# A change to a kernel

A Trainium2 kernel in Tile for eight cores. Each change is traced through the code before it is run; then its result is given, and at the end why.

## The inputs

From the reference program:

~~~python
kernel_name = 'mk_xattn_seq_d2_seqx_r4_47969e'
~~~

The reference program's inputs, by name, type and shape, before any split over the cores:

~~~text
x: bfloat16 [8, 256, 320]
ctx_768: bfloat16 [8, 77, 192]
L0_xattn_Wq: bfloat16 [320, 320]
L0_xattn_Wk: bfloat16 [192, 320]
L0_xattn_Wv: bfloat16 [192, 320]
L0_xattn_Wq_ca: bfloat16 [4, 320]
L0_xattn_Wk_ca: bfloat16 [192, 320]
L0_xattn_Wv_ca: bfloat16 [192, 320]
L0_xattn_Wout: bfloat16 [320, 320]
L0_xattn_b_out: bfloat16 [320]
L1_xattn_Wq: bfloat16 [320, 320]
L1_xattn_Wk: bfloat16 [192, 320]
L1_xattn_Wv: bfloat16 [192, 320]
L1_xattn_Wo: bfloat16 [320, 320]
L1_xattn_bo: bfloat16 [320]
~~~

## The kernel

This version passes the check below. Parts that the changes do not touch are left out, as marked.

~~~python
import math
import ml_dtypes
import numpy as np
from concourse import masks, mybir
from concourse.engine_type import EngineType
from concourse.libnrt import PhysicalAddress, get_dma_mask_from_physical, logical_to_physical_core_id
BF = mybir.dt.bfloat16
F32 = mybir.dt.float32
U32 = mybir.dt.uint32
# ... lines 10 to 16 stand in the diff
C_M8, C_SEL, C_MROW, C_S4, C_RS, C_W = 0, 24, 29, 30, 34, 290
def _consts():
    c = np.zeros((128, C_W), np.float32)
    p = np.arange(128)
    for k in range(3):
        for h in range(8):
            c[:, C_M8 + 8 * k + h] = ((128 * k + p) // 40 == h) & (128 * k + p < 320)
    for r in range(5):
        c[:, C_SEL + r] = p % 32 == r
    c[:, C_MROW] = p % 32 == 8
    for g in range(4):
        c[32 * g + 4, C_S4 + g] = 1.0
    for j in range(2):
        for g in range(4):
            for t in range(4):
                c[73 + t, C_RS + 128 * j + 32 * g + 4 * j + t] = 1.0
    idx = np.linspace(0, 191, 256).astype(np.int64)
    e = np.zeros((128, 2, 256), np.float32)
    for q in range(256):
        e[idx[q] % 128, idx[q] // 128, q] = 1.0
    return c.astype(ml_dtypes.bfloat16), e.astype(ml_dtypes.bfloat16)
def kernel(tc, ins, outs):
    nc = tc.nc
    out = outs[0]
    PE, ACT, DVE, POOL, SP = nc.tensor, nc.scalar, nc.vector, nc.gpsimd, nc.sync
    cnp, enp = _consts()
    cdram = nc.inline_tensor(cnp, name="kconst")
# ... lines 44 to 50 stand in the diff
            return sb.tile(shape, dt, name=name)
        def tM(name, shape):
            return pM.tile(shape, F32, name=name, tag="M")
        def tA(name, shape):
            return pA.tile(shape, F32, name=name, tag="A")
        def tT(name, shape):
            return pT.tile(shape, BF, name=name, tag="T")
        xq = S([128, 2, 384], "xq")
        ctxn = S([77, 192], "ctxn")
        cst = S([128, C_W], "cst")
        idt = S([128, 128], "idt")
        ex = S([128, 2, 256], "ex")
        wqca = S([4, 384], "wqca")
        wq, wout = S([128, 3, 384], "wq"), S([128, 3, 384], "wout")
# ... lines 65 to 67 left out
        wkca, wvca = S([96, 2, 384], "wkca"), S([96, 2, 384], "wvca")
        w2 = S([33, 384], "w2")
        bo33 = S([33, 320], "bo33")
        warm = S([128, 256], "warm")
        DVE.memset(warm[:], 0.0)
        DVE.memset(xq[:, :, 320:384], 0.0)
        DVE.memset(wqca[:, 320:384], 0.0)
        masks.make_identity(nc, idt[:])
        def zero(eng, ap):
            eng.memset(ap.bitcast(U32), 0)
        zero(POOL, wq[64:128, 2, 0:320])
        zero(POOL, wq[:, :, 320:384])
        POOL.memset(wkca[:, :, 320:384], 0.0)
        zero(POOL, wout[64:128, 2, 0:320])
        POOL.memset(wout[:, :, 320:384], 0.0)
        POOL.memset(wvca[:, :, 320:384], 0.0)
        POOL.memset(w2[32:33, 320:384], 0.0)
# ... lines 85 to 92 stand in the diff
            def ld320(eng, t, name):
                eng.dma_start(out=t[:, 0:2, 0:320], in_=ins[name][0:256, :].rearrange("(c p) d -> p c d", p=128))
                eng.dma_start(out=t[0:64, 2, 0:320], in_=ins[name][256:320, :])
            def ld192(eng, t, name):
                eng.dma_start(out=t[:, :, 0:320], in_=ins[name].rearrange("(c p) d -> p c d", p=96))
            ld320(SP, wq, "L0_xattn_Wq")
            ld192(SP, wk, "L0_xattn_Wk")
            ld192(SP, wkca, "L0_xattn_Wk_ca")
            ld192(SP, wv, "L0_xattn_Wv")
            ld320(SP, wout, "L0_xattn_Wout")
            ld192(SP, wvca, "L0_xattn_Wv_ca")
            SP.dma_start(out=w2[32:33, 0:320], in_=ins["L0_xattn_b_out"][:].unsqueeze(0))
            SP.dma_start(out=ex[:], in_=edram[:, :, :])
            ld192(SP, wk1, "L1_xattn_Wk")
            ld320(SP, wq1, "L1_xattn_Wq")
            ld192(SP, wv1, "L1_xattn_Wv")
# ... lines 109 to 115 stand in the diff
        v0x = S([73, 8, 41], "v0x")
        g2blk = S([128, 3, 8, 32], "g2blk")
        xg = S([128, 2, 8, 33], "xg")
        wk1p = S([96, 2, 20, 32], "wk1p")
        wq1p = S([128, 3, 20, 32], "wq1p")
        v1x = S([77, 20, 17], "v1x")
        m1pad = S([128, 2, 128], "m1pad")
        hsn = S([128, 2, 384], "hsn")
        on = S([128, 2, 384], "on")
        p2t = S([33, 256], "p2t")
        k1m = S([128, 4, 77], "k1m")
        every = S([128, 2, 7, 320], "every")
        xt = S([128, 3, 256], "xt")
        u = S([128, 256], "u")
        ca1a = S([128, 2, 192], "ca1a")
        ctxt = S([96, 2, 77], "ctxt")
        wqt = S([128, 3, 320], "wqt")
        g2s = S([128, 3, 32], "g2s")
        k0p = S([128, 4, 73], "k0p")
        k1p = S([128, 5, 77], "k1p")
        q0t = S([128, 2, 4, 128], "q0t")
        ca2A, ca2B = S([128, 2, 128], "ca2A"), S([128, 2, 64], "ca2B")
        ecA, ecB = S([128, 4, 2, 2, 128], "ecA"), S([128, 4, 2, 2, 64], "ecB")
        mt0, mt1 = S([128, 2, 128], "mt0"), S([128, 2, 128], "mt1")
        e0 = S([73, 2, 2, 4, 128], "e0")
        hst = S([128, 3, 2, 128], "hst")
        x1t = S([128, 3, 2, 128], "x1t")
        q1t = S([128, 2, 5, 128], "q1t")
        e1 = S([77, 2, 4, 5, 128], "e1")
        ot = S([128, 3, 2, 128], "ot")
        fin = S([128, 2, 320], "fin")
# ... lines 147 to 152 stand in the diff
        zero(POOL, m0pad[:])
# ... lines 154 to 166 stand in the diff
                    out=wqcablk[:, c, :].rearrange("p (g w) -> p g w", g=4)[:, :, 0:8].rearrange("p g (j t) -> p g j t", j=2),
                    in0=T["pwc"][:, c, :].unsqueeze(1).unsqueeze(1).to_broadcast([128, 4, 2, 4]),
                    in1=cst[:, C_M8 + 8 * c:C_M8 + 8 * c + 8].rearrange("p (g j) -> p g j", j=2).unsqueeze(3).to_broadcast([128, 4, 2, 4]),
                    op=OP.mult)
        def ptw(co):
            if co == 0:
                T["ptw"] = tT("ptw", [128, 3, 320])
            for ci in range(3):
                n = 128 if ci < 2 else 64
                PE.transpose(T["ptw"][:, co, 128 * ci:128 * ci + n], wq[0:n, ci, 128 * co:128 * co + 128], idt[0:n, 0:n])
        def pc1():
            T["pc1"] = [tM("pc1", [128, 2, 256]) for _ in range(4)]
            for j in range(2):
                for g in range(4):
                    PE.matmul(T["pc1"][g][:, j, :], lhsT=ca1a[32 * g:32 * g + 32, j, 0:128], rhs=u[32 * g:32 * g + 32, :],
                              start=True, stop=True, tile_position=(32 * g, 0))
        def redA(g):
            DVE.tensor_reduce(out=mpad[:, 0:2, 32 * g + 8], in_=T["pc1"][g][:], axis=AX.X, op=OP.max, negate=True)
        def pc1b(g):
            T["pc1b", g] = tM("pc1b", [128, 256])
            for j in range(2):
# ... lines 188 to 208 stand in the diff
                              rhs=ca[32 * g:32 * g + 32, :, :], start=True, stop=True, tile_position=(32 * g, 0))
# ... lines 210 to 230 stand in the diff
                for k in range(2):
                    PE.matmul(T["pk0"][:, c, :], lhsT=wkp[:, k, 2 * c:2 * c + 2, :], rhs=ctxt[:, k, 0:73], start=k == 0, stop=k == 1)
        def pq0(t, cs):
            if cs[0] == 0:
                T["pq0", t] = tA("pq0", [128, 4, 128])
# ... lines 236 to 251 stand in the diff
                    out=g2blk[0:r, c, h0:h0 + n, :],
                    in0=g2s[0:r, c, :].unsqueeze(1).to_broadcast([r, n, 32]),
                    in1=cst[0:r, C_M8 + 8 * c + h0:C_M8 + 8 * c + h0 + n].unsqueeze(2).to_broadcast([r, n, 32]),
                    op=OP.mult)
        def pxg(kt):
            T["pxg", kt] = tA("pxg", [128, 8, 32])
            for c in range(3):
                PE.matmul(T["pxg", kt][:], lhsT=xt[:, c, 128 * kt:128 * kt + 128], rhs=g2blk[:, c], start=c == 0, stop=c == 2)
        def pv0():
            T["pv0"] = tA("pv0", [73, 320])
            for k in range(2):
                PE.matmul(T["pv0"][:], lhsT=ctxt[:, k, 0:73], rhs=wv[:, k, :], start=k == 0, stop=k == 1)
        def ps0(t):
            T["ps0", t] = [tM("ps0", [128, 4, 73]) for _ in range(2)]
            for c in range(4):
                for j in range(2):
                    PE.matmul(T["ps0", t][j][:, c, :], lhsT=q0t[64 * j:64 * j + 64, t, c, :], rhs=k0p[64 * j:64 * j + 64, c, :],
                              start=True, stop=True, tile_position=(64 * j, 0))
        def red0(t, j):
            DVE.tensor_reduce(out=m0pad[:, t, 32 * j:32 * j + 4], in_=T["ps0", t][j][:], axis=AX.X, op=OP.max, negate=True)
# ... lines 272 to 277 stand in the diff
            ps = T["pe0", t] = [tM("pe0", [73, 4, 128]) for _ in range(2)]
            for c in range(4):
                for j in range(2):
                    PE.matmul(ps[j][:, c, :], lhsT=k0p[64 * j:64 * j + 64, c, :], rhs=q0t[64 * j:64 * j + 64, t, c, :],
                              start=c == 0, stop=False, tile_position=(64 * j, 0))
        def pe0m(t):
            ps = T["pe0", t]
            for c in range(4):
                for j in range(2):
                    PE.matmul(ps[j][:, c, :], lhsT=cst[32 * j:32 * j + 32, C_SEL + c:C_SEL + c + 1].to_broadcast([32, 73]),
                              rhs=mt0[32 * j:32 * j + 32, t, :], start=False, stop=c == 3, tile_position=(32 * j, 0))
        def exp0(t, j):
            ACT.activation(out=e0[:, t, j], in_=T["pe0", t][j][:], func=AF.Exp)
        def po0(t):
            po = T["po0", t] = tA("po0", [128, 8, 41])
            for j in range(2):
                for c in range(4):
                    PE.matmul(po[:, 2 * c + j, :], lhsT=e0[:, t, j, c, :], rhs=v0x[:, 2 * c + j, :], start=True, stop=True)
        def nrm0(t):
            r0 = S([128, 8], f"r0_{t}", F32)
            DVE.reciprocal(r0[:], T["po0", t][:, :, 40])
            DVE.tensor_tensor(out=hsn[:, t, 0:320].rearrange("p (h d) -> p h d", h=8), in0=T["po0", t][:, :, 0:40],
                              in1=r0[:].unsqueeze(2).to_broadcast([128, 8, 40]), op=OP.mult)
        def pth(t):
            T["pth"] = tT("pth", [128, 3, 128])
# ... lines 303 to 309 stand in the diff
            for h in range(8):
                for kt in range(2):
                    PE.matmul(T["poz", s][:, h, :], lhsT=ec[:, h // 2, kt, h % 2, :], rhs=xg[:, kt, h, :], start=kt == 0, stop=kt == 1)
        def sm_a(s):
            n = 128 if s == 0 else 64
            po = T["poz", s]
            rz = S([n, 8], f"rz{s}", F32)
            DVE.reciprocal(rz[:], po[:, :, 32])
            tm = S([n, 8, 32], f"tm{s}", F32)
            DVE.tensor_tensor(out=tm[:], in0=po[:, :, 0:32], in1=rz[:].unsqueeze(2).to_broadcast([n, 8, 32]), op=OP.mult)
            s2 = S([n, 32], f"s2{s}", F32)
            DVE.tensor_reduce(out=s2[:], in_=tm[:].rearrange("p h j -> p j h"), axis=AX.X, op=OP.add)
            m2 = S([n, 8], f"m2{s}", F32)
            s2v = s2[:].rearrange("p (h t) -> p h t", t=4)
            DVE.tensor_reduce(out=m2[:], in_=s2v, axis=AX.X, op=OP.max)
            DVE.tensor_tensor(out=s2v, in0=s2v, in1=m2[:].unsqueeze(2).to_broadcast([n, 8, 4]), op=OP.subtract)
            T["e2", s] = S([n, 8, 4], f"e2{s}", F32)
            T["s2v", s] = s2v
        def sm_e(s):
            ACT.activation(out=T["e2", s][:], in_=T["s2v", s], func=AF.Exp)
        def sm_b(s):
            n = 128 if s == 0 else 64
            d2 = S([n, 8], f"d2{s}", F32)
            e2 = T["e2", s]
            DVE.tensor_reduce(out=d2[:], in_=e2[:], axis=AX.X, op=OP.add)
            DVE.reciprocal(d2[:], d2[:])
# ... lines 336 to 345 stand in the diff
                for k in range(2):
                    PE.matmul(T["pk1"][:, g, :], lhsT=wk1p[:, k, 4 * g:4 * g + 4, :], rhs=ctxt[:, k, :], start=k == 0, stop=k == 1)
        def pv1():
            T["pv1"] = tA("pv1", [77, 320])
            for k in range(2):
                PE.matmul(T["pv1"][:], lhsT=ctxt[:, k, :], rhs=wv1[:, k, :], start=k == 0, stop=k == 1)
        def pp2(t):
            p = T["pp2"] = tA("pp2", [32, 128])
            PE.matmul(p[:], lhsT=T["p2", 0][:], rhs=ex[:, 0, 128 * t:128 * t + 128], start=True, stop=t == 0)
            if t == 1:
# ... lines 356 to 371 stand in the diff
            pq = T["pq1", t] = [tA("pq1", [128, 3, 128]) for _ in range(2)]
            for g in range(5):
                for k in range(3):
                    PE.matmul(pq[g // 3][:, g % 3, :], lhsT=wq1p[:, k, 4 * g:4 * g + 4, :], rhs=x1t[:, k, t, :], start=k == 0, stop=k == 2)
        def q1c(t):
            ACT.copy(out=q1t[:, t, 0:3, :], in_=T["pq1", t][0][:])
            DVE.tensor_copy(out=q1t[:, t, 3:5, :], in_=T["pq1", t][1][:, 0:2, :])
        def ps1(t, gs):
            for g in gs:
                T["ps1", t, g] = tM("ps1", [128, 5, 77])
            for c in range(5):
                for g in gs:
                    PE.matmul(T["ps1", t, g][:, c, :], lhsT=q1t[32 * g:32 * g + 32, t, c, :], rhs=k1p[32 * g:32 * g + 32, c, :],
                              start=True, stop=True, tile_position=(32 * g, 0))
        def red1(t, g):
            DVE.tensor_reduce(out=m1pad[:, t, 32 * g:32 * g + 5], in_=T["ps1", t, g][:], axis=AX.X, op=OP.max, negate=True)
        def pe1(t, g):
            tl = T["pe1", t, g] = tM("pe1", [77, 4, 128])
            for c in range(4):
                PE.matmul(tl[:, c, :], lhsT=k1p[32 * g:32 * g + 32, c, :], rhs=q1t[32 * g:32 * g + 32, t, c, :],
                          start=c == 0, stop=False, tile_position=(32 * g, 0))
            for c in range(4):
                PE.matmul(tl[:, c, :], lhsT=cst[32 * g:32 * g + 32, C_SEL + c:C_SEL + c + 1].to_broadcast([32, 77]),
                          rhs=mt1[32 * g:32 * g + 32, t, :], start=False, stop=c == 3, tile_position=(32 * g, 0))
        def exp1(t, g):
            ACT.activation(out=e1[:, t, g, 0:4, :], in_=T["pe1", t, g][:], func=AF.Exp)
        def pez(t):
            tz = T["pez", t] = tA("pe1z", [77, 4, 128])
            for g in range(4):
                PE.matmul(tz[:, g, :], lhsT=k1m[:, g, :], rhs=q1t[:, t, 4, :], start=g == 0, stop=False)
        def pezm(t):
            for g in range(4):
                PE.matmul(T["pez", t][:, g, :], lhsT=cst[:, C_S4 + g:C_S4 + g + 1].to_broadcast([128, 77]), rhs=mt1[:, t, :], start=False, stop=g == 3)
        def expz(t):
            ACT.activation(out=e1[:, t, :, 4, :], in_=T["pez", t][:], func=AF.Exp)
        def po1(t, gs):
            if gs[0] == 0:
                T["po1", t] = tA("po1", [128, 16, 17])
            for g in gs:
                for c in range(4):
                    PE.matmul(T["po1", t][:, 4 * c + g, :], lhsT=e1[:, t, g, c, :], rhs=v1x[:, 4 * c + g, :], start=True, stop=True)
        def po1z(t):
            T["po1z", t] = tA("po1z", [128, 4, 17])
            for g in range(4):
                PE.matmul(T["po1z", t][:, g, :], lhsT=e1[:, t, g, 4, :], rhs=v1x[:, 16 + g, :], start=True, stop=True)
        def nrm1(t):
            r1 = S([128, 16], f"r1_{t}", F32)
            DVE.reciprocal(r1[:], T["po1", t][:, :, 16])
            DVE.tensor_tensor(out=on[:, t, 0:256].rearrange("p (h d) -> p h d", h=16), in0=T["po1", t][:, :, 0:16],
                              in1=r1[:].unsqueeze(2).to_broadcast([128, 16, 16]), op=OP.mult)
        def nrm1z(t):
            r1 = S([128, 4], f"r1z_{t}", F32)
            DVE.reciprocal(r1[:], T["po1z", t][:, :, 16])
            DVE.tensor_tensor(out=on[:, t, 256:320].rearrange("p (h d) -> p h d", h=4), in0=T["po1z", t][:, :, 0:16],
                              in1=r1[:].unsqueeze(2).to_broadcast([128, 4, 16]), op=OP.mult)
        def pto(t):
            T["pto", t] = tT("pto", [128, 2, 128])
            for c in range(2):
                PE.transpose(T["pto", t][:, c, :], on[:, t, 128 * c:128 * c + 128], idt[:])
            DVE.tensor_copy(out=ot[:, 0:2, t, :], in_=T["pto", t][:])
        def ptoz(t):
            T["ptoz", t] = tT("ptoz", [128, 128])
            PE.transpose(T["ptoz", t][:], on[:, t, 256:384], idt[:])
            DVE.tensor_copy(out=ot[:, 2, t, :], in_=T["ptoz", t][:])
        def pf(t):
            p = T["pf", t] = tA("pf", [128, 320])
            PE.matmul(p[:], lhsT=p2t[:, 128 * t:128 * t + 128], rhs=bo33[:], start=True, stop=False)
            for c in range(3):
                n = 128 if c < 2 else 64
                PE.matmul(p[:, 128 * c:128 * c + n], lhsT=x1t[:, c, t, :], rhs=idt[:, 0:n], start=False, stop=False)
        def pfo(t, ks):
            for k in ks:
                PE.matmul(T["pf", t][:], lhsT=ot[:, k, t, :], rhs=wo1[:, k, :], start=False, stop=k == 2)
# ... lines 445 to 633 stand in the diff
            for t in range(2):
                recv = cc.sems[t]
                for arm in tc.SwitchCoreId([EngineType.Pool], n=128):
                    r = arm.logical % 8
                    base = arm.logical - r
                    if r == 0:
                        tot = 0
                        for s in range(1, 8):
                            src = logical_to_physical_core_id(base + s, arm.node_id_4)
                            tot += bin(get_dma_mask_from_physical(src, int(arm))).count("1")
# ... lines 644 to 651 left out
        for t in range(2):
            SP.dma_start(out=od[t, :, 0, :], in_=fin[:, t, :])
            SP.dma_start(out=od[t, :, 1:8, :], in_=every[:, t])
~~~

## The check

Each version is built for the chip and then run in the instruction-level simulator with its race detector on. The run must end, and the outputs must be finite and agree with the reference within bounds. A version can fail by a data race, a semaphore race, a deadlock, NaN or inf, wrong values, a read of memory that it has not written, or a refusal by the build. The simulator fills memory that was never written with NaN and refuses most reads of bytes that still belong to an earlier tile. Tile gives a tile its slot at its first write; tiles of one tag take their slots in the order in which the code first writes them, while other ready work may be reordered; a deadlock over slots is found when the kernel is built. The race detector takes semaphore waits and drains, with what follows from them, as order. Queue order serves between TensorE's matmuls and transposes, except in the row-tile case below; on another engine it does not order a compute instruction's write after an earlier compute instruction's read, whatever the distance. It also counts as data races, when nothing orders them, two engines on one PSUM bank and 32-partition quadrant, reads included; two matmuls from different row tiles of one tiling mode into one bank and quadrant; and two Pool instructions in which different Q7 cores both read or both write the same 16 partitions, the cores being counted from each operand's start partition. A wait on an engine's compute instruction covers its earlier compute instructions. Most reads of SBUF or PSUM bytes last written under another tensor's name are refused, padding included.

## Change 1, to the kernel above

~~~diff
--- before.py
+++ after.py
@@ -10,7 +10,7 @@
 AF = mybir.ActivationFunctionType
 OP = mybir.AluOpType
 AX = mybir.AxisListType
-N0, N1, N2 = 10, 2, 2
+FILL = {}
 MESH = ("core_a", "core_b", "hbm")
 def input_shard_spec():
     return {"x": (MESH, None, None), "ctx_768": (MESH, None, None)}
@@ -44,7 +44,8 @@
     edram = nc.inline_tensor(enp, name="kexpand")
     R40 = 1.0 / math.sqrt(40.0)
     with tc.sbuf_pool(name="sb", bufs=1) as sb, \
-            tc.psum_pool(name="pM", bufs=5) as pM, \
+            tc.psum_pool(name="pM", bufs=4) as pM, \
+            tc.psum_pool(name="pW", bufs=1) as pW, \
             tc.psum_pool(name="pA", bufs=2) as pA, \
             tc.psum_pool(name="pT", bufs=1) as pT:
         def S(shape, name, dt=BF):
@@ -85,8 +86,9 @@
         zero(POOL, wo1[64:128, 2, :])
         POOL.memset(bo33[0:32, :], 0.0)
         with tc.manual_schedule(engines={EngineType.SP, EngineType.Activation}):
-            SP.dma_start(out=xq[:, :, 0:320], in_=ins["x"][0].rearrange("(t p) d -> p t d", p=128))
-            ACT.dma_start(out=cst[:], in_=cdram[:, :])
+            SP.dma_start(out=xq[:, 0, 0:320], in_=ins["x"][0, 0:128, :])
+            ACT.dma_start(out=xq[:, 1, 0:320], in_=ins["x"][0, 128:256, :])
+            SP.dma_start(out=cst[:], in_=cdram[:, :])
             ACT.dma_start(out=ctxn[:], in_=ins["ctx_768"][0])
             SP.dma_start(out=wqca[:, 0:320], in_=ins["L0_xattn_Wq_ca"][:, :])
             ACT.preload_act_table_set("exp_and_others")
@@ -109,7 +111,8 @@
             ld320(SP, wo1, "L1_xattn_Wo")
             SP.dma_start(out=bo33[32:33, :], in_=ins["L1_xattn_bo"][:].unsqueeze(0))
         wqcablk = S([128, 3, 128], "wqcablk")
-        mpad = S([128, 3, 128], "mpad")
+        mpad = S([128, 2, 128], "mpad")
+        mpadb = S([128, 128], "mpadb")
         wqp = S([128, 3, 8, 64], "wqp")
         wkp = S([96, 2, 8, 64], "wkp")
         m0pad = S([128, 2, 128], "m0pad")
@@ -147,6 +150,7 @@
         T = {}
         zero(DVE, wqcablk[:])
         zero(DVE, mpad[:])
+        zero(DVE, mpadb[:])
         zero(DVE, wqp[:])
         zero(DVE, wkp[:])
         zero(POOL, g2blk[:])
@@ -154,13 +158,17 @@
         POOL.memset(v0x[:], 1.0)
         POOL.memset(xg[:, :, :, 32:33], 1.0)
         POOL.memset(hsn[:, :, 320:384], 0.0)
-        def fill(ap, n):
-            m, w = ap.shape[0], ap.shape[-1]
-            for _ in range(n):
-                PE.matmul(ap, lhsT=warm[:, 0:m], rhs=warm[:, 0:w], start=True, stop=True)
+        POOL.memset(on[:, :, 320:384], 0.0)
+        POOL.memset(p2t[32:33, :], 1.0)
+        pw = pW.tile([128, 512], F32, name="pwarm", tag="W")
         def busy(n, src):
             for _ in range(n):
-                PE.matmul(pw[:], lhsT=src, rhs=warm[:], start=True, stop=True)
+                PE.matmul(pw[:, 0:128], lhsT=src, rhs=warm[:, 0:128], start=True, stop=True)
+        def key(fn, a):
+            return fn.__name__ + "(" + ", ".join(x if isinstance(x, str) else str(list(x)) if isinstance(x, (range, tuple)) else str(x) if isinstance(x, int) else "pad" for x in a) + ")"
+        def P(fn, *a):
+            busy(FILL.get(key(fn, a), 0), warm[:, 0:128])
+            return fn(*a)
         def U_blk():
             for c in range(3):
                 DVE.tensor_tensor(
@@ -188,21 +196,19 @@
                 PE.matmul(T["pc1b", g][64 * j:64 * j + 64, :], lhsT=ca1a[32 * g:32 * g + 32, j, 128:192], rhs=u[32 * g:32 * g + 32, :],
                           start=True, stop=True, tile_position=(32 * g, 64 * j))
         def redB(g):
-            DVE.tensor_reduce(out=mpad[:, 2, 32 * g + 8:32 * g + 9], in_=T["pc1b", g][:], axis=AX.X, op=OP.max, negate=True)
-        def pca2(s, nf=0):
+            DVE.tensor_reduce(out=mpadb[:, 32 * g + 8:32 * g + 9], in_=T["pc1b", g][:], axis=AX.X, op=OP.max, negate=True)
+        def pca2(s):
             n, c0 = (128, 0) if s == 0 else (64, 128)
             pr2 = T["pca2", s] = tA("pca2", [128, 2, n])
-            fill(pr2[:, 0, :], nf)
             for j in range(2):
                 PE.matmul(pr2[:, j, :], lhsT=cst[0:77, C_RS + 128 * j:C_RS + 128 * j + 128], rhs=ctxn[:, c0:c0 + n], start=j == 0, stop=False)
             for j in range(2):
-                PE.matmul(pr2[:, j, :], lhsT=mpad[:, j if s == 0 else 2, :],
+                PE.matmul(pr2[:, j, :], lhsT=mpad[:, j, :] if s == 0 else mpadb[:],
                           rhs=idt[:] if s == 0 else idt[:, 64 * j:64 * j + 64], start=False, stop=j == 1)
-        def pc2(s, gs, nf=0):
+        def pc2(s, gs):
             n, ca = (128, ca2A) if s == 0 else (64, ca2B)
             for g in gs:
                 T["pc2", s, g] = tM("pc2", [128, 2, 2 * n])
-            fill(T["pc2", s, gs[0]][:, 0, :], nf)
             for kt in range(2):
                 for g in gs:
                     PE.matmul(T["pc2", s, g][:, kt, :], lhsT=u[32 * g:32 * g + 32, 128 * kt:128 * kt + 128],
@@ -210,21 +216,22 @@
         def exp2(s, g):
             ec = ecA if s == 0 else ecB
             ACT.activation(out=ec[:, g].rearrange("p k j c -> p k (j c)"), in_=T["pc2", s, g][:], func=AF.Exp)
-        def head4(name, w):
+        def head4(name):
+            w = wkca if name == "k2blk" else wvca
             pk = T[name] = tA("p" + name, [128, 3, 4])
             for c in range(3):
                 for k in range(2):
                     PE.matmul(pk[:, c, :], lhsT=w[:, k, 128 * c:128 * c + 128], rhs=ctxt[:, k, 73:77], start=k == 0, stop=k == 1)
+        def headc(name):
+            T["s" + name] = S([128, 3, 4], "s" + name)
+            ACT.copy(out=T["s" + name][:], in_=T[name][:])
         def headblk(name):
-            o = S([128, 3, 32], name)
-            sk = S([128, 3, 4], "s" + name)
-            ACT.copy(out=sk[:], in_=T[name][:])
+            o = T["b" + name] = S([128, 3, 32], name)
             POOL.tensor_tensor(
                 out=o[:].rearrange("p c (h t) -> p c h t", h=8),
-                in0=sk[:].unsqueeze(2).to_broadcast([128, 3, 8, 4]),
+                in0=T["s" + name][:].unsqueeze(2).to_broadcast([128, 3, 8, 4]),
                 in1=cst[:, C_M8:C_M8 + 24].rearrange("p (c h) -> p c h", h=8).unsqueeze(3).to_broadcast([128, 3, 8, 4]),
                 op=OP.mult)
-            return o
         def pk0():
             T["pk0"] = tA("pk0", [128, 4, 73])
             for c in range(4):
@@ -236,16 +243,17 @@
             for c in cs:
                 for k in range(3):
                     PE.matmul(T["pq0", t][:, c, :], lhsT=wqp[:, k, 2 * c:2 * c + 2, :], rhs=xt[:, k, 128 * t:128 * t + 128], start=k == 0, stop=k == 2)
-        def pg2(k2blk):
+        def pg2():
             pg = T["pg"] = tA("pg2", [128, 3, 32])
             for ci in range(3):
                 n = 128 if ci < 2 else 64
                 for co in range(3):
-                    PE.matmul(pg[0:n, ci, :], lhsT=wqt[:, co, 128 * ci:128 * ci + n], rhs=k2blk[:, co, :], start=co == 0, stop=co == 2)
-        def g2():
+                    PE.matmul(pg[0:n, ci, :], lhsT=wqt[:, co, 128 * ci:128 * ci + n], rhs=T["bk2blk"][:, co, :], start=co == 0, stop=co == 2)
+        def g2c():
             pg = T["pg"]
             ACT.mul(out=g2s[:, 0:2], in_=pg[:, 0:2, :], mul=R40)
             ACT.mul(out=g2s[0:64, 2], in_=pg[0:64, 2, :], mul=R40)
+        def g2():
             for c, (h0, n) in enumerate(((0, 4), (3, 4), (6, 2))):
                 r = 128 if c < 2 else 64
                 POOL.tensor_tensor(
@@ -272,6 +280,10 @@
         def mT(pad, t):
             T["mt"] = tT("ptm", [128, 128])
             PE.transpose(T["mt"][:], pad[:, t, :], idt[:])
+        def mT0(t):
+            mT(m0pad, t)
+        def mT1(t):
+            mT(m1pad, t)
         def mTc(dst, t):
             DVE.tensor_copy(out=dst[:, t, :], in_=T["mt"][:])
         def pe0(t):
@@ -303,7 +315,7 @@
             for c in range(3):
                 PE.transpose(T["pth"][:, c, :], hsn[:, t, 128 * c:128 * c + 128], idt[:])
         def hstc(t):
-            DVE.tensor_copy(out=hst[:, :, t, :], in_=T["pth"][:])
+            ACT.copy(out=hst[:, :, t, :], in_=T["pth"][:])
         def poz(s):
             ec, n = (ecA, 128) if s == 0 else (ecB, 64)
             T["poz", s] = tA("poz", [n, 8, 33])
@@ -336,10 +348,10 @@
             pp = T["p2", s] = S([n, 32], f"p2{s}")
             DVE.tensor_tensor(out=pp[:].rearrange("p (h t) -> p h t", t=4), in0=e2[:],
                               in1=d2[:].unsqueeze(2).to_broadcast([n, 8, 4]), op=OP.mult)
-        def pw2(v2blk):
+        def pw2():
             T["pw2"] = tA("pw2", [32, 384])
             for c in range(3):
-                PE.matmul(T["pw2"][:], lhsT=v2blk[:, c, :], rhs=wout[:, c, :], start=c == 0, stop=c == 2)
+                PE.matmul(T["pw2"][:], lhsT=T["bv2blk"][:, c, :], rhs=wout[:, c, :], start=c == 0, stop=c == 2)
         def pk1():
             T["pk1"] = tA("pk1", [128, 5, 77])
             for g in range(5):
@@ -356,16 +368,17 @@
                 PE.matmul(p[:], lhsT=T["p2", 1][:], rhs=ex[0:64, 1, 128:256], start=False, stop=True)
         def p2c(t):
             ACT.copy(out=p2t[0:32, 128 * t:128 * t + 128], in_=T["pp2"][:])
-        def px1(t):
-            px = T["px1", t] = tA("px1", [128, 3, 128])
+        def px1i(t):
+            px = T["px1", t] = (tA if t else tM)("px1", [128, 3, 128])
             for c in range(3):
                 PE.matmul(px[:, c, :], lhsT=idt[:], rhs=xt[:, c, 128 * t:128 * t + 128], start=c == 0, stop=False)
+        def px1w(t, last):
+            for c in range(3):
+                PE.matmul(T["px1", t][:, c, :], lhsT=w2[:, 128 * c:128 * c + 128], rhs=p2t[:, 128 * t:128 * t + 128], start=False, stop=last and c == 2)
+        def px1(t, last):
             for c in range(3):
                 for k in range(3):
-                    PE.matmul(px[:, c, :], lhsT=wout[:, k, 128 * c:128 * c + 128], rhs=hst[:, k, t, :], start=False, stop=False)
-        def px1w(t):
-            for c in range(3):
-                PE.matmul(T["px1", t][:, c, :], lhsT=w2[:, 128 * c:128 * c + 128], rhs=p2t[:, 128 * t:128 * t + 128], start=False, stop=c == 2)
+                    PE.matmul(T["px1", t][:, c, :], lhsT=wout[:, k, 128 * c:128 * c + 128], rhs=hst[:, k, t, :], start=False, stop=last and c == 2 and k == 2)
         def x1c(t):
             ACT.copy(out=x1t[:, :, t, :], in_=T["px1", t][:])
         def pq1(t):
@@ -445,189 +458,216 @@
         def finc(t):
             ACT.copy(out=fin[:, t, 0:160], in_=T["pf", t][:, 0:160])
             DVE.tensor_copy(out=fin[:, t, 160:320], in_=T["pf", t][:, 160:320])
+        def ptx(t):
+            T["ptx", t] = tT("ptx", [128, 3, 128]) if t == 0 else pA.tile([128, 3, 128], BF, name="ptx", tag="A")
+            for c in range(3):
+                PE.transpose(T["ptx", t][:, c, :], xq[:, t, 128 * c:128 * c + 128], idt[:])
+        def pwc():
+            T["pwc"] = tM("pwqca", [128, 3, 4])
+            for c in range(3):
+                PE.matmul(T["pwc"][:, c, :], lhsT=wqca[:, 128 * c:128 * c + 128], rhs=idt[0:4, 0:4], start=True, stop=True)
+        def pca():
+            T["pca"] = tM("pca", [128, 2, 192])
+            for j in range(2):
+                PE.matmul(T["pca"][:, j, :], lhsT=cst[0:77, C_RS + 128 * j:C_RS + 128 * j + 128], rhs=ctxn[:], start=True, stop=True)
+        def pu(t):
+            T["pu"] = tM("pu", [128, 128])
+            for c in range(3):
+                PE.matmul(T["pu"][:], lhsT=wqcablk[:, c, :], rhs=xt[:, c, 128 * t:128 * t + 128], start=c == 0, stop=c == 2)
+        def uc(t):
+            DVE.tensor_scalar(out=u[:, 128 * t:128 * t + 128], in0=T["pu"][:], scalar1=R40, scalar2=cst[:, C_MROW:C_MROW + 1], op0=OP.mult, op1=OP.add)
+        def pctx():
+            T["pctx"] = tA("pctx", [96, 2, 77])
+            for k in range(2):
+                PE.matmul(T["pctx"][:, k, :], lhsT=ctxn[:, 96 * k:96 * k + 96], rhs=idt[0:77, 0:77], start=True, stop=True)
         def wqtc(co):
             ACT.copy(out=wqt[:, co], in_=T["ptw"][:, co])
         with tc.manual_schedule(engines={EngineType.PE, EngineType.Activation, EngineType.DVE, EngineType.Pool}):
-            pw = tM("pwarm", [128, 256])
-            busy(N0, warm[:, 0:128])
-            pt = tT("ptx", [128, 2, 3, 128])
-            for t in range(2):
-                for c in range(3):
-                    PE.transpose(pt[:, t, c, :], xq[:, t, 128 * c:128 * c + 128], idt[:])
-            DVE.tensor_copy(out=xt[:, :, 0:128], in_=pt[:, 0])
-            ACT.copy(out=xt[:, :, 128:256], in_=pt[:, 1])
-            T["pwc"] = tA("pwqca", [128, 3, 4])
-            for c in range(3):
-                PE.matmul(T["pwc"][:, c, :], lhsT=wqca[:, 128 * c:128 * c + 128], rhs=idt[0:4, 0:4], start=True, stop=True)
-            pr = tA("pca", [128, 2, 192])
-            for j in range(2):
-                PE.matmul(pr[:, j, :], lhsT=cst[0:77, C_RS + 128 * j:C_RS + 128 * j + 128], rhs=ctxn[:], start=True, stop=True)
+            busy(18, warm[:, 0:128])
+            P(ptx, 0)
+            P(ptx, 1)
+            DVE.tensor_copy(out=xt[:, :, 0:128], in_=T["ptx", 0][:])
+            ACT.copy(out=xt[:, :, 128:256], in_=T["ptx", 1][:])
+            P(pwc)
+            P(pca)
             U_blk()
-            ACT.copy(out=ca1a[:], in_=pr[:])
-            busy(N1, xq[:, 0, 0:128])
-            pu = tA("pu", [128, 256])
-            for c in range(3):
-                PE.matmul(pu[:], lhsT=wqcablk[:, c, :], rhs=xt[:, c, :], start=c == 0, stop=c == 2)
-            DVE.tensor_scalar(out=u[:], in0=pu[:], scalar1=R40, scalar2=cst[:, C_MROW:C_MROW + 1], op0=OP.mult, op1=OP.add)
-            pc = tA("pctx", [96, 2, 77])
-            for k in range(2):
-                PE.matmul(pc[:, k, :], lhsT=ctxn[:, 96 * k:96 * k + 96], rhs=idt[0:77, 0:77], start=True, stop=True)
-            ACT.copy(out=wqp[:, :, :, 0:40], in_=wq[:, :, 0:320].rearrange("p c (h d) -> p c h d", h=8))
-            ACT.copy(out=ctxt[:], in_=pc[:])
+            ACT.copy(out=ca1a[:], in_=T["pca"][:])
+            P(pu, 0)
+            uc(0)
+            P(pu, 1)
+            uc(1)
+            P(pctx)
+            ACT.copy(out=ctxt[:], in_=T["pctx"][:])
+            POOL.tensor_copy(out=wqp[:, :, :, 0:40], in_=wq[:, :, 0:320].rearrange("p c (h d) -> p c h d", h=8))
+            P(pc1)
+            P(head4, "k2blk")
+            headc("k2blk")
+            headblk("k2blk")
             POOL.tensor_copy(out=wkp[:, :, :, 0:40], in_=wk[:].rearrange("p c (h d) -> p c h d", h=8))
-            ptw(0)
-            ptw(1)
-            pc1()
-            ptw(2)
             for co in range(3):
-                wqtc(co)
+                P(ptw, co)
+            ACT.copy(out=wqt[:], in_=T["ptw"][:])
             for g in range(4):
                 redA(g)
-            head4("k2blk", wkca)
-            k2blk = headblk("k2blk")
-            pc1b(0)
-            pq0(0, range(4))
+            P(pq0, 0, range(4))
             ACT.copy(out=q0t[:, 0], in_=T["pq0", 0][:])
-            pc1b(1)
-            pg2(k2blk)
+            P(pc1b, 0)
+            P(pg2)
+            g2c()
             g2()
-            pc1b(2)
-            pk0()
+            P(pc1b, 1)
+            P(pk0)
             ACT.mul(out=k0p[:], in_=T["pk0"][:], mul=R40)
-            pc1b(3)
+            P(pc1b, 2)
+            P(pq0, 1, range(4))
+            ACT.copy(out=q0t[:, 1], in_=T["pq0", 1][:])
+            P(pc1b, 3)
             for g in range(4):
                 redB(g)
+            P(pca2, 0)
+            ACT.copy(out=ca2A[:], in_=T["pca2", 0][:])
+            P(head4, "v2blk")
+            headc("v2blk")
+            headblk("v2blk")
+            P(pc2, 0, (0, 1))
+            exp2(0, 0)
+            P(pca2, 1)
+            DVE.tensor_copy(out=ca2B[:], in_=T["pca2", 1][:])
+            exp2(0, 1)
+            P(ps0, 0)
+            red0(0, 0)
+            red0(0, 1)
+            P(pc2, 0, (2, 3))
+            exp2(0, 2)
+            exp2(0, 3)
+            for kt in range(2):
+                P(pxg, kt)
+                DVE.tensor_copy(out=xg[:, kt, :, 0:32], in_=T["pxg", kt][:])
+            P(ps0, 1)
+            red0(1, 0)
+            red0(1, 1)
+            P(mT0, 0)
+            mTc(mt0, 0)
             zero(POOL, wk1p[:])
             POOL.tensor_copy(out=wk1p[:, :, :, 0:16], in_=wk1[:].rearrange("p c (h d) -> p c h d", h=20))
             zero(POOL, wq1p[:])
             POOL.tensor_copy(out=wq1p[:, 0:2, :, 0:16], in_=wq1[:, 0:2, :].rearrange("p c (h d) -> p c h d", h=20))
             POOL.tensor_copy(out=wq1p[0:64, 2, :, 0:16], in_=wq1[0:64, 2, :].rearrange("p (h d) -> p h d", h=20))
-            POOL.memset(p2t[32:33, :], 1.0)
             POOL.memset(v1x[:], 1.0)
             zero(POOL, m1pad[:])
-            POOL.memset(on[:, :, 320:384], 0.0)
             POOL.memset(k1m[:], 0.0)
-            pca2(0, 4)
-            ACT.copy(out=ca2A[:], in_=T["pca2", 0][:])
-            head4("v2blk", wvca)
-            v2blk = headblk("v2blk")
-            pv0()
+            P(pc2, 1, (0, 1))
+            P(pc2, 1, (2, 3))
+            for g in range(4):
+                exp2(1, g)
+            P(pv0)
             DVE.tensor_copy(out=v0x[:, :, 0:40], in_=T["pv0"][:].rearrange("p (h d) -> p h d", h=8))
-            pc2(0, (0, 1), 2)
-            exp2(0, 0)
-            pca2(1)
-            ACT.copy(out=ca2B[:], in_=T["pca2", 1][:])
-            exp2(0, 1)
-            pc2(0, (2, 3))
-            exp2(0, 2)
-            exp2(0, 3)
-            pq0(1, range(4))
-            DVE.tensor_copy(out=q0t[:, 1], in_=T["pq0", 1][:])
-            ps0(0)
-            red0(0, 0)
-            red0(0, 1)
-            for kt in range(2):
-                pxg(kt)
-                DVE.tensor_copy(out=xg[:, kt, :, 0:32], in_=T["pxg", kt][:])
-            pc2(1, (0, 1))
-            pc2(1, (2, 3))
-            for g in range(4):
-                exp2(1, g)
-            mT(m0pad, 0)
-            mTc(mt0, 0)
-            pw2(v2blk)
-            DVE.tensor_copy(out=w2[0:32, :], in_=T["pw2"][:])
-            ps0(1)
-            red0(1, 0)
-            red0(1, 1)
-            poz(0)
-            pe0(0)
-            pe0m(0)
+            P(poz, 0)
+            sm_a(0)
+            P(mT0, 1)
+            mTc(mt0, 1)
+            P(pe0, 0)
+            P(pe0m, 0)
             exp0(0, 0)
             exp0(0, 1)
-            sm_a(0)
-            mT(m0pad, 1)
-            mTc(mt0, 1)
-            pk1()
-            ACT.mul(out=k1p[:], in_=T["pk1"][:], mul=0.25)
-            poz(1)
-            pe0(1)
-            pe0m(1)
             sm_e(0)
+            P(pw2)
+            P(pe0, 1)
+            P(pe0m, 1)
             exp0(1, 0)
             exp0(1, 1)
+            P(po0, 0)
+            nrm0(0)
             sm_b(0)
-            po0(0)
-            nrm0(0)
+            DVE.tensor_copy(out=w2[0:32, :], in_=T["pw2"][:])
+            P(px1i, 0)
+            P(pth, 0)
+            hstc(0)
+            P(pp2, 0)
+            p2c(0)
+            P(px1, 0, False)
+            P(px1w, 0, True)
+            P(poz, 1)
+            x1c(0)
+            P(pk1)
+            ACT.mul(out=k1p[:], in_=T["pk1"][:], mul=0.25)
+            P(po0, 1)
+            nrm0(1)
+            P(pth, 1)
+            hstc(1)
             sm_a(1)
-            pth(0)
-            hstc(0)
             sm_e(1)
-            pv1()
-            ACT.copy(out=v1x[:, :, 0:16], in_=T["pv1"][:].rearrange("p (h d) -> p h d", h=20))
+            sm_b(1)
+            P(pq1, 0)
+            q1c(0)
+            P(px1i, 1)
+            P(px1, 1, False)
+            P(ps1, 0, range(4))
+            for g in range(4):
+                red1(0, g)
+            P(pp2, 1)
+            p2c(1)
+            P(px1w, 1, True)
+            x1c(1)
             for g in range(4):
                 POOL.tensor_copy(out=k1m[32 * g:32 * g + 32, g, :], in_=k1p[32 * g:32 * g + 32, 4, :])
             for t in range(2):
                 zero(POOL, every[:, t])
-            po0(1)
-            pp2(0)
-            p2c(0)
-            nrm0(1)
-            sm_b(1)
-            px1(0)
-            px1w(0)
-            x1c(0)
-            pth(1)
-            hstc(1)
-            pq1(0)
-            q1c(0)
-            ps1(0, range(4))
-            for g in range(4):
-                red1(0, g)
-            pp2(1)
-            p2c(1)
-            px1(1)
-            px1w(1)
-            x1c(1)
-            mT(m1pad, 0)
+            P(pq1, 1)
+            q1c(1)
+            P(pv1)
+            ACT.copy(out=v1x[:, :, 0:16], in_=T["pv1"][:].rearrange("p (h d) -> p h d", h=20))
+            P(ps1, 1, (0, 1))
+            P(mT1, 0)
             mTc(mt1, 0)
-            pq1(1)
-            q1c(1)
-            for g in range(4):
-                ps1(1, (g,))
-                red1(1, g)
-            pez(0)
-            pezm(0)
-            for g in range(4):
-                pe1(0, g)
-                exp1(0, g)
+            P(pe1, 0, 0)
+            exp1(0, 0)
+            P(pe1, 0, 1)
+            exp1(0, 1)
+            red1(1, 0)
+            red1(1, 1)
+            P(ps1, 1, (2,))
+            red1(1, 2)
+            P(pe1, 0, 2)
+            exp1(0, 2)
+            P(pe1, 0, 3)
+            exp1(0, 3)
+            P(ps1, 1, (3,))
+            red1(1, 3)
+            P(pez, 0)
+            P(pezm, 0)
             expz(0)
-            mT(m1pad, 1)
+            P(mT1, 1)
             mTc(mt1, 1)
-            pez(1)
-            pezm(1)
-            po1(0, range(4))
+            P(pe1, 1, 0)
+            exp1(1, 0)
+            P(po1, 0, range(4))
             nrm1(0)
-            for g in range(4):
-                pe1(1, g)
-                exp1(1, g)
+            P(pe1, 1, 1)
+            exp1(1, 1)
+            P(pe1, 1, 2)
+            exp1(1, 2)
+            P(pe1, 1, 3)
+            exp1(1, 3)
+            P(pto, 0)
+            P(po1z, 0)
+            nrm1z(0)
+            P(pez, 1)
+            P(pezm, 1)
             expz(1)
-            po1z(0)
-            nrm1z(0)
-            pto(0)
-            pf(0)
-            ptoz(0)
-            pfo(0, range(3))
+            P(pf, 0)
+            P(ptoz, 0)
+            P(pfo, 0, range(3))
             finc(0)
-            po1(1, range(4))
+            P(po1, 1, range(4))
             nrm1(1)
-            pto(1)
-            po1z(1)
+            P(pf, 1)
+            P(pto, 1)
+            P(po1z, 1)
             nrm1z(1)
-            pf(1)
-            pfo(1, range(2))
-            ptoz(1)
-            pfo(1, (2,))
+            P(pfo, 1, range(2))
+            P(ptoz, 1)
+            P(pfo, 1, (2,))
             finc(1)
         od = out.rearrange("r (t p) d -> t p r d", p=128)
         with tc.collective(replica_groups=[list(range(8))], shared_outs=[every[:]], sems=2) as cc:
~~~

### Trace

1. Hunks in order.
- `N0, N1, N2` becomes `FILL = {}`.
- `pM` goes from 5 to 4 bufs, and a new `pW` has 1.
- The x load splits over SP and ACT; `cst` moves to SP.
- `mpad` shrinks to [128,2,128], and `mpadb` [128,128] is new and zeroed.
- The memsets of `on` and `p2t` move earlier. `fill` goes. `pw` lives in `pW`. `key` and `P` are new.
- `redB` and `pca2` use `mpadb`.
- `head4`/`headc`/`headblk`, `pg2`/`g2c`/`g2`, `mT0`/`mT1` and `px1i`/`px1w`/`px1` are split; `hstc` moves to ACT.
- `ptx`, `pwc`, `pca`, `pu`, `uc` and `pctx` become functions with other tags.
- The manual schedule is rewritten.

2. PSUM space. The sum is 4 + 1 + 2 + 1 = 8 banks of 2 KiB. `pw` is 512 fp32, exactly one bank. `ptx` 1 is bf16 [128,3,128], 768 bytes, under tag "A". `mpad` loses 256 bytes per partition and `mpadb` adds 256, so SBUF does not grow.

3. Wrapper. `FILL.get(key(fn, a), 0)` is always 0, so `busy` in `P` emits nothing. `range(4)`, `(2,)`, `"k2blk"` and `False` all become strings without error. `busy(18, ...)` writes only `pw[:, 0:128]` from `warm`, which `DVE.memset(warm[:], 0.0)` wrote. Nobody reads `pw`.

4. Front. `xq[:, 0, 0:320]` and `xq[:, 1, 0:320]` are both loaded, and columns 320:384 are memset, so `ptx` reads written bytes. `pu(t)` and `uc(t)` fill `u` halves 0:128 and 128:256, and `T["pu"]` is consumed before it is rebound. M slots are pwc, pca, pu0, pu1, then four `pc1`. Their releases are `U_blk`, the `ca1a` copy and the two `uc`, none needing `pc1`. The four row tiles of `pc1` write four separate banks.

5. Does `pca2(1)` keep its bits right without `fill`? At j=0 `start=True` clears the whole bank; j=1 finds its columns clear and overwrites; then `mpadb[:]` accumulates on both. The Trainium skill's PSUM page gives the zero region as the bank by the written quadrants, which suits this. `mpadb` is zeroed, and `redB` writes columns 8, 40, 72 and 104. `mpad[:, j, :]` for s=0 matches `redA`'s `0:2`. `ca2B` by DVE is [128,2,64], the shape of the tile.

6. Pool. `wqp` is now copied by `POOL.tensor_copy` from SBUF to SBUF; `wqp` was zeroed by DVE, and Tile tracks that write-after-write. `headblk` reads `T["s" + name]` in SBUF, written by ACT in `headc`, so Pool never touches PSUM. `T["bk2blk"]` and `T["bv2blk"]` are set before `pg2` and `pw2` are called. `p2t[32:33]` and `on[:, :, 320:384]` are disjoint from the later ACT and DVE writes.

7. M slots through the middle. `pc1b` 0..3 take those freed by `redA`; `pc2(0,(0,1))` and `ps0(0)` take those freed by `redB`. `pc2(0,(2,3))` waits for `exp2(0,0)` and `exp2(0,1)`, which precede it on ACT and need only `ca2A`. `ps0(1)` waits for `red0(0,*)`, `pc2(1,*)` for `exp2(0,2..3)` and `red0(1,*)`, then `pe0` for `exp2(1,*)`. `px1i(0)` follows four `pe0` tiles, so it waits for one `exp0`, issued earlier.

8. A slots, first part: ptx1, pctx, k2blk, pq0, pg2, pk0, pq0, pca2, v2blk, pca2, pxg0, pxg1, pv0, poz0. Each reader stands directly behind its producer and ahead of the next taker. `pw2` is read late, behind `nrm0(0)` and `sm_b(0)` on DVE. `po0(0)` needs the slot of `poz(0)`, freed by `sm_a(0)`, which is ahead. `pp2(0)` then needs p2 from `sm_b(0)`, and PE has already issued `po0(0)`. No cycle.

9. The tight place. Both A slots hold `poz(1)` and `pk1` when `po0(1)` makes its first write. `poz(1)` is read by `sm_a(1)`, which stands on DVE after `nrm0(1)`, and `nrm0(1)` reads `po0(1)`. Were `po0(1)` bound to the slot of `poz(1)`, PE and DVE would wait on each other. `pk1`, however, is read only by `ACT.mul(out=k1p[:], ...)`, which on ACT follows `x1c(0)`, itself behind `px1w(0, True)`, already issued on PE. Slots come from a free pool, so `po0(1)` can take the bank of `pk1`. Under that allocation `nrm0(1)` runs, then `sm_a(1)`, and `pq1(0)` gets both banks. A strict rotation would deadlock; the free-pool rule speaks against it. This remains the main doubt.

10. `px1` accumulation. `px1i` starts only at c=0; c=1,2 overwrite cleared columns. t=0 then runs `px1(0, False)` and `px1w(0, True)`, t=1 the same pair with `pp2(1)` between, in the other A bank. `w2[0:32]` is copied before `px1w(0)`, and row 32 is loaded and padded. `p2t[:, 0:128]` comes from `p2c(0)` plus the memset row. For t=0 the largest index is floor(127·191/255)=95, so `p2` 0 alone suffices.

11. Tail. `ps1(0)` needs four M banks: `x1c(0)` and the `exp0` reads free them. `ps1(1,(0,1))` and `pe1(0,0..1)` use those of `red1(0,*)`. `ps1(1,(2,))` needs `exp1(0,0)` or `red1(1,0)`; DVE runs `mTc(mt1, 0)` first, whose `mT1(0)` is already issued. `mT1(1)` follows `red1(1,3)`. On A: px1(1) and pp2(1) free for `pq1(1)` by `x1c(1)` and `p2c(1)`; `pv1` and `pez(0)` use what `q1c(1)` frees; `po1(0)` uses that of `pv1`; `po1z(0)` that of `expz(0)`; `pez(1)` that of `nrm1(0)`; `pf(0)` that of `nrm1z(0)`. `po1(1)` waits for `expz(1)`, `pf(1)` for `finc(0)`, and `po1z(1)` for `nrm1(1)`, ahead of `nrm1z(1)`.

12. T slot, one bank: ptx0, ptw, mT0 twice, pth twice, mT1 twice, pto0, ptoz0, pto1, ptoz1. The `wqt` copy on ACT precedes `mT0(0)`; `hstc(0)` precedes `pth(1)`; the DVE copies inside `pto`/`ptoz` precede the next. `ptoz` reads `on[:, t, 256:384]`, with 320:384 memset and the rest from `nrm1z`.

13. Weighing. No unwritten read, illegal operand or lost accumulation bit appears, and the dependencies are ones Tile tracks. The riskiest access is the first write of `po0(1)`, closed by `ACT.mul(out=k1p[:], in_=T["pk1"][:], mul=0.25)` freeing a bank of the tag. The forecast is a pass, with a slot deadlock there as the chief alternative.

Verdict before the run: it passes the check (chance of passing: 77 in 100).

### Result

The version passed the check.

## Why change 1 passed

A near version deadlocked:

~~~text
concourse.bass_interp.DeadlockException: Deadlock detected!
Tile ps1_706 (needed by I-710, InstMatmult from kernel.py::393) is waiting for a slot of tag 'M' of pool 'pM' (bufs=4); all of that tag's slots are held by ps1_703, ps1_704, ps1_705, px1_690.
If the tiles on a line above must be live at the same time, raise bufs= for their tag or give some of them another tag.
Core 0, ins I-711, InstMatmult from kernel.py::393 deadlocked waiting for instruction I-710, InstMatmult from kernel.py::393 to start in instruction I-711
Core 0, ins I-712, InstMatmult from kernel.py::393 deadlocked waiting for instruction I-711, InstMatmult from kernel.py::393 to start in instruction I-712
[cut]
~~~

From that version to this one:

~~~diff
--- before.py
+++ after.py
@@ -281,4 +281,8 @@
             T["mt"] = tT("ptm", [128, 128])
             PE.transpose(T["mt"][:], pad[:, t, :], idt[:])
+        def mT0(t):
+            mT(m0pad, t)
+        def mT1(t):
+            mT(m1pad, t)
         def mTc(dst, t):
             DVE.tensor_copy(out=dst[:, t, :], in_=T["mt"][:])
@@ -366,5 +370,5 @@
             ACT.copy(out=p2t[0:32, 128 * t:128 * t + 128], in_=T["pp2"][:])
         def px1i(t):
-            px = T["px1", t] = tM("px1", [128, 3, 128])
+            px = T["px1", t] = (tA if t else tM)("px1", [128, 3, 128])
             for c in range(3):
                 PE.matmul(px[:, c, :], lhsT=idt[:], rhs=xt[:, c, 128 * t:128 * t + 128], start=c == 0, stop=False)
@@ -543,5 +547,5 @@
             red0(1, 0)
             red0(1, 1)
-            P(mT, m0pad, 0)
+            P(mT0, 0)
             mTc(mt0, 0)
             zero(POOL, wk1p[:])
@@ -561,5 +565,5 @@
             P(poz, 0)
             sm_a(0)
-            P(mT, m0pad, 1)
+            P(mT0, 1)
             mTc(mt0, 1)
             P(pe0, 0)
@@ -615,5 +619,5 @@
             ACT.copy(out=v1x[:, :, 0:16], in_=T["pv1"][:].rearrange("p (h d) -> p h d", h=20))
             P(ps1, 1, (0, 1))
-            P(mT, m1pad, 0)
+            P(mT1, 0)
             mTc(mt1, 0)
             P(pe1, 0, 0)
@@ -634,5 +638,5 @@
             P(pezm, 0)
             expz(0)
-            P(mT, m1pad, 1)
+            P(mT1, 1)
             mTc(mt1, 1)
             P(pe1, 1, 0)
~~~

The place that decides for pool `pM` is `ps1(0, range(4))`. It opens four "M" tiles, and `pM` has `bufs=4`, so no other "M" tile may then be waiting on later PE work. `px1i(1)` is issued just before it, and its tile is finished only by `px1w(1, True)` and read by `x1c(1)`, both after `ps1`.

The line that keeps it right is `px = T["px1", t] = (tA if t else tM)("px1", [128, 3, 128])`, which puts the t=1 tile in `pA`. `q1c(0)` frees both "A" banks; `px1i(1)` and `pp2(1)` take them, and `x1c(1)` and `p2c(1)` free them for `pq1(1)`. `px1(0)` may stay in "M", since `x1c(0)` reads it before `ps1(0)` needs the bank.

The near version used `tM` for both; the other lines that differ only wrap the same `mT` calls. Its message lists ps1_703, ps1_704, ps1_705 and px1_690 as holders while ps1_706 waits. px1_690 is the t=1 tile: its release stands behind the waiting matmul on PE, and the fourth `ps1` cannot start. The deciding rule is the message's own: tiles live at once must not exceed the tag's `bufs`.

On a chip. No chip run of this version is shown, and a pass in the simulator leaves that open.

The trace in hindsight. The forecast was right. Step 11 decided it: four "M" banks for `ps1(0)`, freed by `x1c(0)` and the `exp0` reads, with `px1(1)` counted on "A". It never says that the t=1 tag is what avoids a fifth "M" tile, and step 1 lists the `px1i` split without the tag change.

Step 9's doubt over `po0(1)` is settled for the build. Counting the "A" tiles in turn over two slots gives `po0(1)` the slot of `poz(1)`, which would deadlock, so the pass speaks for the free pool.

Step 1 is wrong on one point that changes nothing: it gives `ptx` and `pctx` other tags, but `pctx` stays on "A" and `ptx` for t=0 stays on "T", as steps 8 and 12 count them. None rested on left-out lines.

To carry over. When a change opens an accumulator early and closes it later on the same engine, count it as live across every tile first written in between, and compare that count with the tag's `bufs`.
